# A change to a kernel

A Trainium2 kernel in raw Bass. Each change is traced through the code before it is run; then its result is given, and at the end why.

## The inputs

From the reference program:

~~~python
kernel_name = 'mk_gnn_preln_d2_gnn_r8_1e8d78'
~~~

The reference program's inputs, by name, type and shape:

~~~text
x: float32 [3750, 256]
src: int32 [120000]
dst: int32 [120000]
edge_type_8: int32 [120000]
L0_gnn_conv_weights: float32 [8, 4, 256, 64]
L0_gnn_attn_l: float32 [8, 4, 64]
L0_gnn_attn_r: float32 [8, 4, 64]
L0_gnn_h_bias: float32 [256]
L1_gnn_basis: float32 [4, 256, 256]
L1_gnn_comp: float32 [8, 4]
L1_gnn_loop_w: float32 [256, 256]
L1_gnn_h_bias: float32 [256]
L1_gnn_ln_gamma: float32 [256]
L1_gnn_ln_beta: float32 [256]
~~~

## The kernel

This version passes the check below. Parts that the changes do not touch are left out, as marked.

~~~python
from contextlib import ExitStack
import concourse.bass as bass
import numpy as np
from concourse import mybir
N, E, D, NREL, NH, HD = 3750, 120000, 256, 8, 4, 64
NB = 30
TAIL = N - (NB - 1) * 128
PAIRS = (E + NB * 255) // 256
CH = 2 * PAIRS
G = 32
GROUPS = [(k, min(G, CH - k)) for k in range(0, CH, G)]
KT = -(-CH // 128)
ER, EC = 125, 960
EP = E + 128
ROW0 = D + NH
FAR = 1048576.0
NEG = -1e30
CUT = 1e31
BIG = float(2.0**100)
# ... lines 20 to 23 left out
class Queue:
    def __init__(self, sem, lag=0):
        self.items, self.sem, self.n, self.lag = [], sem, 0, lag
    def __call__(self, fn, *waits):
        if self.lag and self.n >= self.lag:
            waits = (*waits, (self.sem, self.n + 1 - self.lag))
        self.n += 1
        self.items.append((fn, waits, (self.sem, 1)))
        return (self.sem, self.n)
    def quiet(self, fn, *waits):
        self.items.append((fn, waits, None))
    def dma(self, stream, fn, *waits):
        stream[1] += 16
        self.items.append((fn, waits, (stream[0], 16)))
        return (stream[0], stream[1])
    def last(self):
        return (self.sem, self.n)
    def play(self, eng):
        seen = {}
        for fn, waits, inc in self.items:
            for w in waits:
                if w is not None and seen.get(w[0].num, 0) < w[1]:
                    eng.wait_ge(w[0], w[1])
                    seen[w[0].num] = w[1]
            ins = fn(eng)
            if inc is not None:
                ins.then_inc(inc[0], inc[1])
def program(nc, x, src, dst, et, w0, al, ar, hb0, basis, comp, loopw, hb1, gam, bet, out):
    tab0 = nc.dram_tensor("tab0", [NB * 128 * NREL, ROW0], F32).ap()
    tab1 = nc.dram_tensor("tab1", [NB * 128 * NREL, D], F32).ap()
    w1d = nc.dram_tensor("w1d", [128, 18 * 256], F32).ap()
    sdst = nc.dram_tensor("sdst", [EP, 1], F32).ap()
# ... lines 56 to 61 stand in the diff
        def sb(name, shape, dt=F32):
            return ctx.enter_context(nc.sbuf_tensor(name, shape, dt))
        def sem(name):
            return ctx.enter_context(nc.semaphore(name))
        def stream(name):
            return [sem(name), 0]
        X = sb("X", [128, NB, D])
        ACC = sb("ACC", [128, NB * ROW0])
        Z = sb("Z", [128, 2 * G * ROW0])
        FE = Z[:, :].rearrange("p (s k f) -> p s k f", s=2, f=ROW0)
        ST = Z[:, 0:2 * NREL * ROW0].rearrange("p (s r f) -> p s r f", s=2, f=ROW0)
        z0 = 2 * NREL * ROW0
        W0 = Z[:, z0:z0 + 4096].rearrange("p (c n) -> p c n", c=2)
        BAS = Z[:, z0 + 4096:z0 + 6144].rearrange("p (c b o) -> p c b o", c=2, b=4)
        PRD = Z[:, z0 + 6144:z0 + 8192]
        ALR = Z[:, z0 + 8192:z0 + 12288].rearrange("p (a n) -> p a n", a=2)
# ... lines 78 to 93 stand in the diff
        ones = sb("ones", [128, 128])
        k9, n9 = GROUPS[-1]
        sel9 = sb("sel9", [128, 4 * n9])
        rows = sb("rows", [128, 4, D])
        cmp_ = sb("cmp", [128, 32])
        wel = sb("wel", [128, 2, 64])
        st6 = sb("st6", [128, NB, 6])
        mv = sb("mv", [128, NB, 2])
# ... lines 102 to 107 left out
        H0 = sb("H0", [128, 2, D])
        io30 = sb("io30", [128, NB])
        kid = sb("kid", [128, KT])
# ... lines 111 to 118 left out
        t830 = sb("t830", [128, KT, NB])
        bk = sb("bk", [128, KT])
        lo = sb("lo", [128, KT])
        off = sb("off", [128, KT])
        offi = sb("offi", [128, KT], I32)
        bkc = sb("bkc", [128, KT])
        bkt = sb("bkt", [KT, 128])
        b260 = sb("b260", [KT, 128], I32)
        b32 = sb("b32", [KT, 128], I32)
# ... lines 128 to 133 stand in the diff
        DTS = sb("DTS", [128, 128])
        QQ = sb("QQ", [128, 129])
        FW = sb("FW", [128, 128])
        BW = sb("BW", [128, 128])
        MX = sb("MX", [128, 128])
        ZR = sb("ZR", [128, 128])
        EX = sb("EX", [128, 128])
        PK = sb("PK", [128, 4])
# ... lines 142 to 148 stand in the diff
        CC = sb("CC", [128, 2])
        g4 = sb("g4", [1, 8, 4])
        gdl = sb("gdl", [1, 4])
        sp4 = sb("sp4", [1, 4])
        F4 = sb("F4", [128, 4])
        nxi = sb("nxi", [ER, 1], I32)
        nxt = sb("nxt", [ER, 1])
        vio = sb("vio", [1, 1])
        flag = sb("flag", [1, 1], I32)
        qi = TH[0:ER, :, :].rearrange("p k r -> p (k r)").bitcast(I32).rearrange("p (a q) -> p a q", a=2)
        qf_ = ERM[0:ER, 0:16, :].rearrange("p k r -> p (k r)").rearrange("p (a q) -> p a q", a=4)
        qc = sb("qc", [ER, 8])
        qn = sb("qn", [ER, 2], I32)
        qs = FW[0:ER, 0:60].rearrange("p (a n) -> p a n", a=2)
        PB = [ctx.enter_context(nc.psum_tensor(f"PB{i}", [128, 512], F32)) for i in range(8)]
        V, S, P = (Queue(sem(f"s_{n}"), lag=2) for n in ("dve", "act", "pool"))
# ... lines 165 to 170 stand in the diff
        def v(fn, *w):
            return V(fn, V.last(), *w)
        zx = V(lambda e: e.memset(X[:, NB - 1, :], 0.0))
        Y.dma(d_e, lambda e: e.dma_start(DN.bitcast(I32), dst.rearrange("(p c) -> p c", c=EC)))
        Y.dma(d_e, lambda e: e.dma_start(SN.bitcast(I32), src.rearrange("(p c) -> p c", c=EC)))
        zn = V(lambda e: e.memset(nxi[:, :], 1 << 20))
        Y.dma(d_e, lambda e: e.dma_start(nxi[0:ER - 1, :], dst[EC:E].rearrange("(p c) -> p c", c=EC)[:, 0:1]), zn)
        got_e = Y.dma(d_e, lambda e: e.dma_start(TN.bitcast(I32), et.rearrange("(p c) -> p c", c=EC)))
        full = (NB - 1) * 128
        Y.dma(d_x, lambda e: e.dma_start(X[:, 0:NB - 1, :], x[0:full, :].rearrange("(b p) f -> p b f", p=128)))
        got_x = Y.dma(d_x, lambda e: e.dma_start(X[0:TAIL, NB - 1, :], x[full:N, :]), zx)
        wv = w0.rearrange("r h (c p) d -> c p (r h) d", p=128)
        for c in range(2):
            S.dma(d_w, lambda e, c=c: e.dma_start(
                W0[:, c, :].rearrange("p (a d) -> p a d", d=HD), wv[c]))
        for a, t in enumerate((al, ar)):
            got_w = S.dma(d_w, lambda e, a=a, t=t: e.dma_start(
                ALR[:, a, :], t.rearrange("(o r) h d -> o (r h d)", o=1).to_broadcast([128, 2048])))
        for c in range(2):
            S.dma(d_m, lambda e, c=c: e.dma_start(
                BAS[:, c, :, :], basis.rearrange("b (c p) o -> c p b o", p=128)[c]))
        S.dma(d_m, lambda e: e.dma_start(
            cmp_[:, :], comp.rearrange("(o r) b -> o (r b)", o=1).to_broadcast([128, 32])))
        for i, t in enumerate((hb0, hb1, gam, bet)):
            got_m = S.dma(d_m, lambda e, i=i, t=t: e.dma_start(
                rows[:, i, :], t.rearrange("(o n) -> o n", o=1).to_broadcast([128, D])))
        P(lambda e: e.memset(ident[:, :], 0.0))
        P(lambda e: e.memset(sel[:, :, :], 0.0))
        P(lambda e: e.memset(ones[:, :], 1.0))
        P(lambda e: e.memset(zer[:, :], 0.0))
        P(lambda e: e.memset(QQ[:, :], 0.0))
        P(lambda e: e.memset(ACC[:, :], 0.0))
        P(lambda e: e.memset(gdl[:, :], -1.0))
        P(lambda e: e.memset(sp4[:, :], 0.0))
        P(lambda e: e.memset(cnp[:, :], 0.0))
        P(lambda e: e.iota(iob[:, :], [[1, 128]], base=0, channel_multiplier=0,
                           allow_small_or_imprecise_dtypes=True))
        P(lambda e: e.iota(io30[:, :], [[1, NB]], base=0, channel_multiplier=0,
                           allow_small_or_imprecise_dtypes=True))
        c1 = P(lambda e: e.iota(kid[:, :], [[128, KT]], base=0, channel_multiplier=1,
                                allow_small_or_imprecise_dtypes=True))
        P(lambda e: e.affine_select(out=ident[:, :], in_=ident[:, :], compare_op=ALU.not_equal, fill=1.0,
                                    base=0, pattern=[[-1, 128]], channel_multiplier=1), c1)
        consts = P(lambda e: e.affine_select(
# ... lines 215 to 220 stand in the diff
        def norm_scale(after):
            v(lambda e: e.tensor_scalar(ve[:, :], mv[:, :, 1], 1e-5, None, ALU.add), after)
            a = S(lambda e: e.activation(sd[:, :], ve[:, :], ACT.Sqrt), V.last())
            V(lambda e: e.reciprocal(rs[:, :], sd[:, :]), a)
            return v(lambda e: e.scalar_tensor_tensor(nmr[:, :], mv[:, :, 0], -1.0, rs[:, :], ALU.mult, ALU.mult))
        for b in range(NB):
            V(lambda e, b=b: e.bn_stats(st6[:, b, :], X[:, b, :]), got_x if b else got_x)
            v(lambda e, b=b: e.bn_aggr(mv[:, b, :], st6[:, b, :]))
        norm0 = norm_scale(None)
        for a in range(2):
            for c in range(2):
                v(lambda e, a=a, c=c: e.tensor_tensor(PRD, W0[:, c, :], ALR[:, a, :], ALU.mult), got_w)
                got_wel = v(lambda e, a=a, c=c: e.tensor_reduce(
                    wel[:, c, 32 * a:32 * a + 32], PRD.rearrange("p (n d) -> p n d", d=HD), AX, ALU.add))
# ... lines 235 to 237 left out
        def sort_if_needed(e):
            di, dr = qi[:, 1, 0:1], qi[:, 0, 0:ER]
            drf, eq, tree, lower = (qf_[:, i, :] for i in range(4))
            dcf, tot, rank, cnt, new, key, last, pos = (qc[:, i:i + 1] for i in range(8))
# ... lines 242 to 251 left out
            def total(link, to):
                w = 64
                while w:
# ... lines 255 to 257 left out
            def piece(i, second):
                link, done = chain(q_c[second], i * (28 if second else 26))
                e.dma_start(di, dst[bass.ds(i * ER, ER)].rearrange("(p o) -> p o", o=1)).then_inc(q_l[second], 16)
                e.dma_start(dr, dst[bass.ds(i * ER, ER)].rearrange("(o q) -> o q", o=1).to_broadcast([ER, ER]))\
                    .then_inc(q_l[second], 16)
                if second:
                    e.dma_start(key, okey[bass.ds(i * ER, ER)].rearrange("(p o) -> p o", o=1)).then_inc(q_l[second], 16)
                hold(q_l[second], (i + 1) * (48 if second else 32))
                e.indirect_dma_start(cnt, None, place, bass.IndirectOffsetOnAxis(ap=di, axis=0)).then_inc(q_g[second], 16)
# ... lines 267 to 281 left out
                if second:
                    link(e.tensor_tensor(pos, cnt, rank, ALU.add))
                    link(e.tensor_copy(qn[:, 1:2], pos))
                    at = bass.IndirectOffsetOnAxis(ap=qn[:, 1:2], axis=0)
                    e.indirect_dma_start(sdst, at, dcf, None).then_inc(q_p[second], 16)
                    e.indirect_dma_start(skey, at, key, None).then_inc(q_p[second], 16)
# ... lines 288 to 290 left out
            with e.If(e.value_load(flag[0:1, 0:1], min_val=0, max_val=E) > 0):
# ... lines 292 to 312 left out
                e.dma_start(eq[:, 0:ER], rtot.rearrange("(o q) -> o q", o=1).to_broadcast([ER, ER])).then_inc(q_0, 16)
# ... lines 314 to 323 left out
        state = {}
        def edge_steps():
# ... lines 326 to 352 left out
            v(lambda e: e.scalar_tensor_tensor(nbf[:, :], stt[:, 1:NB + 1], 255.0, stt[:, 0:NB], ALU.add, ALU.subtract))
# ... lines 354 to 357 left out
            v(lambda e: e.tensor_tensor(bse[:, :], inc[:, :], nch[:, :], ALU.subtract))
            v(lambda e: e.scalar_tensor_tensor(bse[:, :], bse[:, :], -128.0, stt[:, 0:NB], ALU.mult, ALU.add))
            yield
            kb = kid[:, :].unsqueeze(2).to_broadcast([128, KT, NB])
            def over(t):
                return t[:, :].unsqueeze(1).to_broadcast([128, KT, NB])
            v(lambda e: e.tensor_tensor(t830[:, :, :], over(inc), kb, ALU.is_le))
            v(lambda e: e.tensor_reduce(bk[:, :], t830[:, :, :], AX, ALU.add))
            v(lambda e: e.tensor_tensor(t830[:, :, :], over(io30),
                                        bk[:, :].unsqueeze(2).to_broadcast([128, KT, NB]), ALU.is_equal))
            v(lambda e: e.tensor_tensor(t830[:, :, :], t830[:, :, :], over(bse), ALU.mult))
            v(lambda e: e.tensor_reduce(off[:, :], t830[:, :, :], AX, ALU.add))
            v(lambda e: e.scalar_tensor_tensor(off[:, :], kid[:, :], 128.0, off[:, :], ALU.mult, ALU.add))
            v(lambda e: e.tensor_scalar(off[:, :], off[:, :], float(E), None, ALU.min))
            o = v(lambda e: e.tensor_copy(offi[:, :], off[:, :]))
            v(lambda e: e.tensor_scalar(lo[:, :], bk[:, :], 128.0, None, ALU.mult))
            b_ = v(lambda e: e.tensor_scalar(bkc[:, :], bk[:, :], float(NB - 1), None, ALU.min))
            m = T(lambda e: e.transpose(PB[5][0:KT, 256:384], bkc[:, :], ident[:, :]), b_, consts, state["free5"])
            V(lambda e: e.tensor_copy(bkt[:, :], PB[5][0:KT, 256:384]), m)
            v(lambda e: e.tensor_scalar(b260[:, :], bkt[:, :], float(ROW0), None, ALU.mult))
            state["blocks"] = v(lambda e: e.tensor_scalar(b32[:, :], bkt[:, :], 32.0, None, ALU.mult))
            state["free5"] = V.last()
            yield
            P.quiet(sort_if_needed, state["flag"], stored_d, stored_k)
            for t in range(KT):
                at = bass.IndirectOffsetOnAxis(ap=offi[:, t:t + 1], axis=0)
                P.dma(d_off, lambda e, t=t, at=at: e.indirect_dma_start(TD[:, t, :], None, sdst, at), o, stored_d)
                got = P.dma(d_off, lambda e, t=t, at=at: e.indirect_dma_start(TK[:, t, :], None, skey, at), o, stored_k)
            for _ in range(4):
# ... lines 387 to 392 stand in the diff
                V(lambda e, t=t: e.tensor_copy(DL[:, 128 * t:128 * t + 128], PB[5][:, 256:384]), m1, m2)
                state["free5"] = V(lambda e, t=t: e.tensor_copy(KI[:, 128 * t:128 * t + 128], PB[5][:, 384:512]), m2)
                yield
            state["edges"] = V.last()
        def w1_steps():
            for c in range(2):
                for r in range(NREL):
                    o = PRD[:, 256 * r:256 * r + 256]
                    V(lambda e, c=c, r=r, o=o: e.tensor_scalar(o, BAS[:, c, 0, :], cmp_[:, 4 * r:4 * r + 1], None, ALU.mult),
                      got_m, got_wel, state.get("w1"))
                    for b in range(1, 4):
                        last = v(lambda e, c=c, r=r, b=b, o=o: e.scalar_tensor_tensor(
                            o, BAS[:, c, b, :], cmp_[:, 4 * r + b:4 * r + b + 1], o, ALU.mult, ALU.add))
                    yield
                state["w1"] = Y.dma(d_w1, lambda e, c=c: e.dma_start(w1d[:, 2304 * c:2304 * c + 2048], PRD), last)
        for c in range(2):
            Y.dma(d_w1, lambda e, c=c: e.dma_start(w1d[:, 2304 * c + 2048:2304 * c + 2304],
                                                   loopw.rearrange("(c p) o -> c p o", p=128)[c]))
        def table(layer, wts, got_wts, normed, side=()):
            side = list(side)
            width = ROW0 if layer == 0 else D
            dst_tab = (tab0, tab1)[layer].rearrange("(b p r) f -> b p r f", p=128, r=NREL)
            tr, cp, hh, free, done = {}, {}, {}, {}, {}
            def head(b):
                s = b % 2
                hh[b] = S(lambda e: e.activation(H[:, s, :], X[:, b, :], ACT.Relu, bias=nmr[:, b:b + 1],
                                                 scale=rs[:, b:b + 1]),
                          normed(b), tr.get(b - 2), done.get(b - 2))
                for c in range(2):
                    tr[b] = T(lambda e, c=c: e.transpose(PB[6 + s][:, 128 * c:128 * c + 128],
                                                         H[:, s, 128 * c:128 * c + 128], ident[:, :]),
                              hh[b], consts, cp.get(b - 2))
                cp[b] = V(lambda e: e.tensor_copy(HT[:, s, :], PB[6 + s][:, 0:256]), tr[b], free.get(("mm", b - 2)))
            def body(b):
# ... lines 427 to 435 left out
                for c in range(2):
                    m = T(lambda e, c=c: e.matmul(PB[4][:, 0:n], HT[:, s, 128 * c:128 * c + 128],
                                                  wel[:, c, :] if layer == 0 else wts[:, c, 2048:2304],
                                                  start=(c == 0), stop=(c == 1)), got_wel, free.get((4, b - 1)))
                free[("mm", b)] = m
                for j in range(4):
                    q = (V, V, S, S)[j]
                    o = ST[:, s, 2 * j:2 * j + 2, 0:D]
                    i = PB[j][:, :].rearrange("p (r f) -> p r f", r=2)
                    if q is V:
                        free[(j, b)] = q(lambda e, o=o, i=i: e.tensor_copy(o, i), ms[j], stored.get(b - 2))
                    else:
                        free[(j, b)] = q(lambda e, o=o, i=i: e.activation(o, i, ACT.Copy), ms[j], stored.get(b - 2))
                if layer == 0:
                    V(lambda e: e.tensor_copy(ST[:, s, :, D:ROW0], PB[4][:, 0:32].rearrange("p (r h) -> p r h", h=4)), m)
                    ev = V(lambda e: e.tensor_copy(ERB[:, 32 * b:32 * b + 32], PB[4][:, 32:64]), m)
                    free[(4, b)] = ev
                else:
                    a = ACC[:, ROW0 * b:ROW0 * b + D]
                    V(lambda e: e.tensor_tensor(a, PB[4][:, 0:D], H[:, s, :], ALU.add), m, hh[b])
                    free[(4, b)] = V.last()
                    done[b] = v(lambda e: e.tensor_tensor(a, a, rows[:, 1, :], ALU.add))
                stored[b] = Y.dma(d_tab[s], lambda e: e.dma_start(
                    dst_tab[b], ST[:, s, :, 0:width]), free[(3, b)], V.last())
            stored = {}
            head(0)
            for b in range(NB):
                if b + 1 < NB:
                    head(b + 1)
                body(b)
                if b >= 1:
                    for g in side:
                        next(g, None)
            for g in side:
                for _ in g:
                    pass
# ... lines 472 to 656 stand in the diff
            V(lambda e, b=b, s=s: e.tensor_scalar(dn4[:, s, :], ACC[:, ROW0 * b + D:ROW0 * (b + 1)], 1e-30, None, ALU.max), V.last())
            v(lambda e, s=s: e.reciprocal(rc4[:, s, :], dn4[:, s, :]))
            v(lambda e, a=a, s=s: e.tensor_tensor(H0[:, s, :].rearrange("p (h d) -> p h d", h=4), a,
                                                  rc4[:, s, :].unsqueeze(2).to_broadcast([128, 4, HD]), ALU.mult))
            v(lambda e, s=s: e.tensor_tensor(H0[:, s, :], H0[:, s, :], rows[:, 0, :], ALU.add), got_m)
            v(lambda e, b=b, s=s: e.tensor_tensor(X[:, b, :], X[:, b, :], H0[:, s, :], ALU.add))
            v(lambda e, b=b: e.bn_stats(st6[:, b, :], X[:, b, :]))
            v(lambda e, b=b: e.bn_aggr(mv[:, b, :], st6[:, b, :]))
# ... lines 665 to 678 stand in the diff
            V(lambda e, b=b, a=a: e.bn_stats(st6[:, b, :], a), u)
            v(lambda e, b=b: e.bn_aggr(mv[:, b, :], st6[:, b, :]))
        norm2 = norm_scale(V.last())
        for b in range(NB):
            a = ACC[:, ROW0 * b:ROW0 * b + D]
            u = S(lambda e, a=a, b=b: e.activation(a, a, ACT.Identity, bias=nmr[:, b:b + 1], scale=rs[:, b:b + 1]), norm2)
            w = P(lambda e, b=b: e.tensor_tensor(X[:, b, :], X[:, b, :], rows[:, 3, :], ALU.add), norm1, act_done, V.last(), got_m)
            V(lambda e, a=a: e.tensor_tensor(a, a, rows[:, 2, :], ALU.mult), u)
            o = v(lambda e, a=a, b=b: e.tensor_tensor(X[:, b, :], X[:, b, :], a, ALU.add), w)
            if b % 5 == 4 and b < NB - 1:
                Y.dma(d_out, lambda e, b=b: e.dma_start(
                    out[(b - 4) * 128:(b + 1) * 128, :].rearrange("(b p) f -> p b f", p=128), X[:, b - 4:b + 1, :]), o)
        Y.dma(d_out, lambda e: e.dma_start(out[25 * 128:full, :].rearrange("(b p) f -> p b f", p=128), X[:, 25:NB - 1, :]), o)
        Y.dma(d_out, lambda e: e.dma_start(out[full:N, :], X[0:TAIL, NB - 1, :]), o)
        Y.quiet(lambda e: e.wait_ge(d_out[0], d_out[1]))
        ctx.enter_context(nc.allow_non_contiguous_dma(reason="columns of at most 125 words"))
        block = ctx.enter_context(nc.Block())
        @block.sync
        def _(eng):
            Y.play(eng)
        @block.gpsimd
        def _(eng):
            P.play(eng)
        @block.vector
        def _(eng):
            V.play(eng)
        @block.scalar
        def _(eng):
            S.play(eng)
        @block.tensor
        def _(eng):
            T.play(eng)
# ... lines 711 to 725 left out
~~~

## The check

Each version is built for the chip and then run in the instruction-level simulator with its race detector on. The run must end, and the outputs must be finite and agree with the reference within bounds. A version can fail by a data race, a semaphore race, a deadlock, NaN or inf, wrong values, a read of memory that it has not written, or a refusal by the build. The simulator fills memory that was never written with NaN and refuses most reads of bytes that still belong to an earlier tile. The race detector takes semaphore waits and drains, with what follows from them, as order. Queue order serves between TensorE's matmuls and transposes, except in the row-tile case below; on another engine it does not order a compute instruction's write after an earlier compute instruction's read, whatever the distance. It also counts as data races, when nothing orders them, two engines on one PSUM bank and 32-partition quadrant, reads included; two matmuls from different row tiles of one tiling mode into one bank and quadrant; and two Pool instructions in which different Q7 cores both read or both write the same 16 partitions, the cores being counted from each operand's start partition. A wait on an engine's compute instruction covers its earlier compute instructions. Most reads of SBUF or PSUM bytes last written under another tensor's name are refused, padding included.

## Change 1, to the kernel above

~~~diff
--- before.py
+++ after.py
@@ -56,6 +56,7 @@
     skey = nc.dram_tensor("skey", [EP, 1], F32).ap()
     okey = nc.dram_tensor("okey", [E], F32).ap()
     place = nc.dram_tensor("place", [N, 1], F32).ap()
+    dlt = nc.dram_tensor("dlt", [KT * 128, 128], BF16).ap()
     rtot = nc.dram_tensor("rtot", [ER], F32).ap()
     ctx = ExitStack()
     with ctx:
@@ -78,16 +79,19 @@
         W1 = Z[:, z0:z0 + 18 * 256].rearrange("p (c n) -> p c n", c=2)
         OHZ = sb("OHZ", [128, 2 * G * 128])
         OH = OHZ[:, :].rearrange("p (s k d) -> p s k d", s=2, d=128)
+        DLB = OHZ[:, G * 128:].bitcast(BF16).rearrange("p (s k e) -> p s k e", s=2, e=128)
         DN, SN, TN, KN, JN = (OHZ[0:ER, EC * i:EC * (i + 1)] for i in range(5))
         TK = OHZ[:, 4800:5824].rearrange("p (t e) -> p t e", e=128)
         TL = OHZ[:, 5824:6848].rearrange("p (t e) -> p t e", e=128)
         H = OHZ[:, 6848:7360].rearrange("p (s f) -> p s f", s=2)
         HT = OHZ[:, 7360:7872].rearrange("p (s f) -> p s f", s=2)
-        ERB = sb("ERB", [128, NB * 32])
+        ERB = Z[:, z0 + 8192:z0 + 8192 + NB * 32]
+        ERR = Z[:, z0 + 9216:z0 + 9216 + NB * 32]
+        ER3 = sb("ER3", [128, 3, NB * 32], BF16)
+        idb = sb("idb", [128, 128], BF16)
         DL = sb("DL", [128, KT * 128], BF16)
         KI = sb("KI", [128, KT * 128], I32)
         TD = sb("TD", [128, KT, 128])
-        OHT = sb("OHT", [128, 2, 512])
         iob = sb("iob", [128, 128])
         ident = sb("ident", [128, 128])
         sel = sb("sel", [128, 4, 128])
@@ -128,6 +132,7 @@
         ki7 = sb("ki7", [128, G], I32)
         TH = sb("TH", [128, G, NREL])
         ERM = sb("ERM", [128, G, 32])
+        TLB = ERM[:, 0:16, :].rearrange("p k r -> p (k r)").bitcast(BF16).rearrange("p (t e) -> p t e", e=128)
         ERS = sb("ERS", [128, G * 4])
         EV = sb("EV", [128, G * 4])
         E2 = sb("E2", [128, G * 4])
@@ -142,7 +147,7 @@
         RV = sb("RV", [1, 4, 128])
         cont = sb("cont", [1, 128])
         sing = sb("sing", [1, 128])
-        gate = sb("gate", [1, 128])
+        MK = sb("MK", [1, 4, 128])
         sf = sb("sf", [1, 128])
         tb = sb("tb", [1, 128])
         CF = sb("CF", [1, 2, 128])
@@ -165,6 +170,8 @@
         T, Y = (Queue(sem(f"s_{n}")) for n in ("pe", "sp"))
         d_e, d_x, d_w, d_m = (stream(f"d_{n}") for n in ("edges", "x", "weights", "misc"))
         d_key, d_dst, d_off, d_w1 = (stream(f"d_{n}") for n in ("key", "dst", "off", "w1"))
+        d_dlt = stream("d_dlt")
+        d_dlb = [stream("d_dlb0"), stream("d_dlb1")]
         d_tab = [stream("d_tab0"), stream("d_tab1")]
         d_fe = [stream("d_fe0"), stream("d_fe1")]
         d_out = stream("d_out")
@@ -215,6 +222,7 @@
             out=sel[:, :, :].rearrange("p q (h k) -> p q h k", k=32),
             in_=sel[:, :, :].rearrange("p q (h k) -> p q h k", k=32), compare_op=ALU.not_equal, fill=1.0,
             base=0, pattern=[[-32, 4], [0, 4], [-1, 32]], channel_multiplier=1), c1)
+        V(lambda e: e.tensor_copy(idb[:, :], ident[:, :]), consts)
         V(lambda e: e.tensor_copy(
             sel9[:, :].rearrange("p (h k) -> p h k", h=4),
             sel[:, (k9 // 32) % 4, :].rearrange("p (h k) -> p h k", k=32)[:, :, 0:n9]), consts)
@@ -387,6 +395,8 @@
                 yield
             loc = V(lambda e: e.tensor_tensor(TL[:, :, :], TD[:, :, :],
                                               lo[:, :].unsqueeze(2).to_broadcast([128, KT, 128]), ALU.subtract), got)
+            cl = v(lambda e: e.tensor_copy(TLB[:, :, :], TL[:, :, :]))
+            state["dlt"] = Y.dma(d_dlt, lambda e: e.dma_start(dlt.rearrange("(t p) e -> p t e", p=128), TLB[:, :, :]), cl)
             for t in range(KT):
                 m1 = T(lambda e, t=t: e.transpose(PB[5][:, 256:384], TL[:, t, :], ident[:, :]), loc, state["free5"])
                 m2 = T(lambda e, t=t: e.transpose(PB[5][:, 384:512], TK[:, t, :], ident[:, :]), got, state["free5"])
@@ -472,185 +482,276 @@
             return [stored[NB - 2], stored[NB - 1]], T.last(), S.last()
         state["free5"] = None
         stored, pe_done, act_done = table(0, W0, got_w, lambda b: norm0, [edge_steps(), w1_steps()])
-        ready0 = [*stored, pe_done, act_done, state["w1"], state["edges"], V.last(), (d_key[0], d_key[1]), (d_dst[0], d_dst[1])]
-        def fetch(g, tab, width, waits):
+        for i in range(3):
+            v(lambda e, i=i: e.tensor_copy(ER3[:, i, :], (ERB, ERR, ERR)[i]))
+            if i < 2:
+                v(lambda e, i=i: e.tensor_tensor(ERR, (ERB, ERR)[i], ER3[:, i, :], ALU.subtract))
+        ready0 = [*stored, pe_done, act_done, state["w1"], state["edges"], state["dlt"], V.last(), (d_key[0], d_key[1]), (d_dst[0], d_dst[1])]
+        NG = len(GROUPS)
+        summed = {}
+        def fetch(g, tab, width, *waits):
             k0, n = GROUPS[g]
             for k in range(n):
                 at = bass.IndirectOffsetOnAxis(ap=KI[:, k0 + k:k0 + k + 1], axis=0)
                 t = P.dma(d_fe[g % 2], lambda e, k=k, at=at: e.indirect_dma_start(
-                    FE[:, g % 2, k, 0:width], None, tab, at), *waits)
+                    FE[:, g % 2, k, 0:width], None, tab, at), summed.get((g - 2, k // 8)), *waits)
             return t
-        def onehot(g, *waits):
+        pair_free = [None, None]
+        def block_at(e, table_, k, top):
+            return e.value_load(table_[k // 128:k // 128 + 1, k % 128:k % 128 + 1], min_val=0, max_val=top)
+        def pairs(g, first, end, width, slot, ready):
             k0, n = GROUPS[g]
-            return V(lambda e: e.tensor_tensor(
-                OH[:, g % 2, 0:n, :], DL[:, k0:k0 + n].unsqueeze(2).to_broadcast([128, n, 128]),
-                iob[:, :].unsqueeze(1).to_broadcast([128, n, 128]), ALU.is_equal), *waits)
-        pair_free = [None, None]
-        def gather_sums(g, width, ready):
-            k0, n = GROUPS[g]
-            regs = {}
+            regs, wait = {}, None
             def load(e):
-                for q in range(n // 2):
-                    k = k0 + 2 * q
-                    regs[q] = e.value_load(b260[k // 128:k // 128 + 1, k % 128:k % 128 + 1],
-                                           min_val=0, max_val=(NB - 1) * ROW0)
+                for q in range(first, end):
+                    regs[q] = block_at(e, b260, k0 + 2 * q, (NB - 1) * ROW0)
+            def add(q, m):
+                p = PB[6 + q % 2][:, 0:width]
+                def go(e):
+                    a = ACC[:, bass.ds(regs[q], width)]
+                    return e.tensor_tensor(a, a, p, ALU.add)
+                pair_free[q % 2] = v(go, m)
             V.quiet(load)
-            for q in range(n // 2):
-                p = PB[6 + q % 2][:, 0:width]
+            for q in range(first, end):
                 for i in range(2):
                     k = 2 * q + i
-                    m = T(lambda e, p=p, k=k, i=i: e.matmul(p, OH[:, g % 2, k, :], FE[:, g % 2, k, 0:width],
-                                                            start=(i == 0), stop=(i == 1)),
+                    m = T(lambda e, q=q, k=k, i=i: e.matmul(PB[6 + q % 2][:, 0:width], OH[:, slot, k, :],
+                                                            FE[:, g % 2, k, 0:width], start=(i == 0), stop=(i == 1)),
                           ready(k), pair_free[q % 2])
-                def add(e, q=q, p=p):
-                    a = ACC[:, bass.ds(regs[q], width)]
-                    return e.tensor_tensor(a, a, p, ALU.add)
-                pair_free[q % 2] = v(add, m)
-            return m
-        sums = {}
-        psT = [None, None]
-        erfree = [None]
-        prev = {"exps": None, "rows": None, "w": None}
-        def attend(g, fetched):
+                summed[g, q // 4] = m
+                if wait:
+                    add(*wait)
+                wait = (q, m)
+                yield
+            if wait:
+                add(*wait)
+                yield
+        ps_oh, ps_er = [None, None], None
+        dlb, oht, ohs, scaled, er_done = {}, {}, {}, {}, {}
+        row_free, et_free, cf_free = None, None, None
+        def load_targets(g, *waits):
             k0, n = GROUPS[g]
-            R, s = 4 * n, g % 2
-            oh = onehot(g, sums.get(g - 2), *(ready0 if g == 0 else ()))
-            for q in range(n // 4):
-                for i in range(4):
-                    t = T(lambda e, q=q, i=i: e.transpose(PB[q % 2][:, 128 * i:128 * i + 128], OH[:, s, 4 * q + i, :], ident[:, :]),
-                          oh, psT[q % 2])
-                a = S(lambda e, q=q: e.activation(OHT[:, q % 2, :], PB[q % 2][:, :], ACT.Copy), t, state.get(("oht", q % 2)))
-                psT[q % 2] = a
-                for i in range(0, 4, 2):
-                    k = k0 + 4 * q + i
-                    reg = {}
-                    def load(e, k=k, reg=reg):
-                        reg[0] = e.value_load(b32[k // 128:k // 128 + 1, k % 128:k % 128 + 1],
-                                              min_val=0, max_val=(NB - 1) * 32)
-                    T.quiet(load)
-                    for j in range(2):
-                        kk = 4 * q + i + j
-                        m = T(lambda e, q=q, i=i, j=j, kk=kk, reg=reg: e.matmul(
-                            PB[2 + kk // 16][:, 32 * (kk % 16):32 * (kk % 16) + 32],
-                            OHT[:, q % 2, 128 * (i + j):128 * (i + j) + 128], ERB[:, bass.ds(reg[0], 32)],
-                            start=True, stop=True), a, erfree[0])
-                state[("oht", q % 2)] = m
-            V(lambda e: e.tensor_scalar(ki7[:, 0:n], KI[:, k0:k0 + n], 7, None, ALU.bitwise_and))
+            dlb[g] = Y.dma(d_dlb[g % 2], lambda e: e.dma_start(
+                DLB[:, g % 2, 0:n, :].rearrange("p k e -> p (k e)"),
+                dlt[k0:k0 + n, :].rearrange("(o k) e -> o (k e)", o=1).to_broadcast([128, n * 128])), *waits)
+        def turned(g):
+            n = GROUPS[g][1]
+            d = DLB[:, g % 2, 0:n, :].rearrange("p k e -> p (k e)")
+            oht[g] = V(lambda e: e.tensor_scalar(d, d, kid[:, 0:1], None, ALU.is_equal), dlb[g])
+        def target_scores(g):
+            k0, n = GROUPS[g]
+            for q in range(n // 2):
+                reg = {}
+                T.quiet(lambda e, q=q, reg=reg: reg.update({0: block_at(e, b32, k0 + 2 * q, (NB - 1) * 32)}))
+                for k in (2 * q, 2 * q + 1):
+                    for i in range(3):
+                        m = T(lambda e, k=k, i=i, reg=reg: e.matmul(
+                            PB[2 + k // 16][:, 32 * (k % 16):32 * (k % 16) + 32], DLB[:, g % 2, k, :],
+                            ER3[:, i, bass.ds(reg[0], 32)], start=(i == 0), stop=(i == 2)), oht[g], ps_er)
+                er_done[g, q // 8] = m
+                yield
+        def onehots(g, c):
+            n = GROUPS[g][1]
+            w = min(8, n - c)
+            i = c // 8 % 2
+            p = PB[i][:, :].bitcast(BF16)[:, 0:128 * w]
+            for k in range(w):
+                t = T(lambda e, k=k: e.transpose(p[:, 128 * k:128 * k + 128], DLB[:, g % 2, c + k, :], idb[:, :]),
+                      oht[g], ps_oh[i])
+            ps_oh[i] = S(lambda e: e.activation(OH[:, 0, c:c + w, :].rearrange("p k d -> p (k d)"), p, ACT.Copy), t)
+            for k in range(c, c + w):
+                ohs[g, k] = ps_oh[i]
+            return t
+        def types(g):
+            nonlocal ps_er
+            k0, n = GROUPS[g]
+            V(lambda e: e.tensor_scalar(ki7[:, 0:n], KI[:, k0:k0 + n], 7, None, ALU.bitwise_and), V.last())
             v(lambda e: e.tensor_tensor(TH[:, 0:n, :], ki7[:, 0:n].unsqueeze(2).to_broadcast([128, n, NREL]),
                                         iob[:, 0:NREL].unsqueeze(1).to_broadcast([128, n, NREL]), ALU.is_equal))
             for c in range(0, n, 16):
                 w = min(16, n - c)
-                last = V(lambda e, c=c, w=w: e.tensor_tensor(
+                ps_er = v(lambda e, c=c, w=w: e.tensor_tensor(
                     ERM[:, c:c + w, :].rearrange("p k (r h) -> p (k r) h", h=4),
                     PB[2 + c // 16][:, 0:32 * w].rearrange("p (a h) -> p a h", h=4),
                     TH[:, c:c + w, :].rearrange("p k r -> p (k r)").unsqueeze(2).to_broadcast([128, w * NREL, 4]),
-                    ALU.mult), m, V.last())
-            erfree[0] = last
-            v(lambda e: e.tensor_reduce(ERS[:, 0:R].rearrange("p (k h) -> p k h", h=4),
+                    ALU.mult), er_done[g, c // 16])
+            v(lambda e: e.tensor_reduce(ERS[:, 0:4 * n].rearrange("p (k h) -> p k h", h=4),
                                         ERM[:, 0:n, :].rearrange("p k (r h) -> p k h r", h=4), AX, ALU.add))
+        def head_rows(n):
+            return (lambda t: t.rearrange("p (h k) -> p h k", h=4),
+                    lambda t: t.rearrange("p (h k) -> p h k", h=4)[:, :, 0],
+                    lambda t: t.rearrange("p (h k) -> p h k", h=4)[:, :, n - 1])
+        c0, cgv, g0, m0, fz, fe, fm, s0 = (g4[:, i, :] for i in range(8))
+        def targets(g):
+            nonlocal et_free, row_free
+            k0, n = GROUPS[g]
+            R = 4 * n
+            hk, first, final = head_rows(n)
+            sl = sel[:, (k0 // 32) % 4, :] if n == G else sel9[:, :]
+            d = T(lambda e: e.matmul(PB[4][0:R, 128:256], sl, TD[:, k0 // 128, :], start=True, stop=True), et_free)
+            et_free = V(lambda e: e.tensor_scalar(DTS[0:R, :], PB[4][0:R, 128:256], BIG, None, ALU.mult), d, V.last())
+            v(lambda e: e.tensor_tensor(QQ[0:R, 1:128], DTS[0:R, 0:127], DTS[0:R, 1:128], ALU.subtract))
+            pk = V(lambda e: e.tensor_copy(PK[0:R, 2:4], DTS[0:R, 0:128:127]))
+            for i in (2, 3):
+                t = T(lambda e, i=i: e.transpose(PB[5][0:1, 128 * i:128 * i + R], PK[0:R, i:i + 1], ident[0:R, 0:R]),
+                      pk, row_free)
+            yield
+            row_free = V(lambda e: e.tensor_copy(
+                RV[:, 2:4, 0:R], PB[5][0:1, 256:512].rearrange("p (a r) -> p a r", r=128)[:, :, 0:R]), t)
+            df, dl, co, si = RV[:, 2, 0:R], RV[:, 3, 0:R], cont[:, 0:R], sing[:, 0:R]
+            ga, gb, mf, mb = (MK[:, i, 0:R] for i in range(4))
+            v(lambda e: e.tensor_tensor(hk(co)[:, :, 1:n], hk(df)[:, :, 1:n], hk(dl)[:, :, 0:n - 1], ALU.is_equal))
+            V(lambda e: e.tensor_tensor(first(co), first(df), gdl[:, :], ALU.is_equal))
+            V(lambda e: e.tensor_tensor(si, df, dl, ALU.is_equal))
+            V(lambda e: e.memset(final(gb), -CUT))
+            yield
+            v(lambda e: e.tensor_copy(gdl[:, :], final(dl)))
+            V(lambda e: e.tensor_tensor(ga, co, si, ALU.mult))
+            V(lambda e: e.tensor_tensor(hk(gb)[:, :, 0:n - 1], hk(si)[:, :, 0:n - 1], hk(co)[:, :, 1:n], ALU.mult))
+            V(lambda e: e.tensor_scalar(ga, ga, 1.0, CUT, ALU.subtract, ALU.mult))
+            V(lambda e: e.tensor_scalar(hk(gb)[:, :, 0:n - 1], hk(gb)[:, :, 0:n - 1], 1.0, CUT, ALU.subtract, ALU.mult))
+            yield
+            V(lambda e: e.tensor_scalar(mf, co, 1.0, CUT, ALU.subtract, ALU.mult))
+            V(lambda e: e.tensor_copy(s0, first(ga)))
+            V(lambda e: e.tensor_copy(c0, first(mf)))
+            V(lambda e: e.memset(first(ga), -CUT))
+            v(lambda e: e.tensor_copy(hk(mb)[:, :, 0:n - 1], hk(mf)[:, :, 1:n]))
+            V(lambda e: e.memset(final(CF[:, 1, 0:R]), -CUT), cf_free)
+        def attend(g, fetched):
+            nonlocal et_free, row_free, cf_free
+            k0, n = GROUPS[g]
+            R, s = 4 * n, g % 2
+            hk, first, final = head_rows(n)
             v(lambda e: e.tensor_tensor(EV[:, 0:R].rearrange("p (h k) -> p k h", h=4), FE[:, s, 0:n, D:ROW0],
                                         ERS[:, 0:R].rearrange("p (k h) -> p k h", h=4), ALU.add), fetched)
             ev = v(lambda e: e.scalar_tensor_tensor(E2[:, 0:R], EV[:, 0:R], 0.2, EV[:, 0:R], ALU.mult, ALU.max))
-            m = T(lambda e: e.transpose(PB[4][0:R, 0:128], E2[:, 0:R], ident[:, :]), ev, prev["w"])
-            sl = sel[:, (k0 // 32) % 4, :] if n == G else sel9[:, :]
-            d = T(lambda e: e.matmul(PB[4][0:R, 128:256], sl, TD[:, k0 // 128, :], start=True, stop=True))
-            et_ = PB[4][0:R, 0:128]
-            V(lambda e: e.tensor_scalar(DTS[0:R, :], PB[4][0:R, 128:256], BIG, None, ALU.mult), d)
-            v(lambda e: e.tensor_tensor(QQ[0:R, 1:128], DTS[0:R, 0:127], DTS[0:R, 1:128], ALU.subtract))
+            m = T(lambda e: e.transpose(PB[4][0:R, 0:128], E2[:, 0:R], ident[:, :]), ev, et_free)
+            et_, etr = PB[4][0:R, 0:128], PB[4][0:R, 127::-1]
             qf, qb = QQ[0:R, 0:128], QQ[0:R, 128:0:-1]
-            etr = PB[4][0:R, 127::-1]
-            v(lambda e: e.tensor_tensor_scan(FW[0:R, :], qf, et_, NEG, ALU.add, ALU.max))
+            v(lambda e: e.tensor_tensor(cgv, c0, sp4[:, :], ALU.add))
+            V(lambda e: e.tensor_tensor(g0, s0, sp4[:, :], ALU.add))
+            yield
+            v(lambda e: e.tensor_tensor_scan(FW[0:R, :], qf, et_, NEG, ALU.add, ALU.max), m)
             V(lambda e: e.tensor_tensor_scan(BW[0:R, 127::-1], qb, etr, NEG, ALU.add, ALU.max))
-            V(lambda e: e.tensor_copy(PK[0:R, 2:4], DTS[0:R, 0:128:127]))
             v(lambda e: e.tensor_copy(PK[0:R, 0:1], FW[0:R, 127:128]))
             pk = v(lambda e: e.tensor_copy(PK[0:R, 1:2], BW[0:R, 0:1]))
-            for i in range(4):
+            for i in range(2):
                 t = T(lambda e, i=i: e.transpose(PB[5][0:1, 128 * i:128 * i + R], PK[0:R, i:i + 1], ident[0:R, 0:R]),
-                      pk, prev["rows"])
-            prev["rows"] = V(lambda e: e.tensor_copy(
-                RV[:, :, 0:R], PB[5][0:1, :].rearrange("p (a r) -> p a r", r=128)[:, :, 0:R]), t)
-            def hk(t):
-                return t.rearrange("p (h k) -> p h k", h=4)
-            L, B, df, dl = (RV[:, i, 0:R] for i in range(4))
-            co, si, ga = cont[:, 0:R], sing[:, 0:R], gate[:, 0:R]
+                      pk, row_free)
+            yield
+            row_free = V(lambda e: e.tensor_copy(
+                RV[:, 0:2, 0:R], PB[5][0:1, 0:256].rearrange("p (a r) -> p a r", r=128)[:, :, 0:R]), t)
+            L, B = RV[:, 0, 0:R], RV[:, 1, 0:R]
+            ga, gb, mf, mb = (MK[:, i, 0:R] for i in range(4))
             Fr, Br = CF[:, 0, 0:R], CF[:, 1, 0:R]
-            def first(t):
-                return hk(t)[:, :, 0]
-            def final(t):
-                return hk(t)[:, :, n - 1]
-            c0, cgv, g0, m0, fz, fe, fm = (g4[:, i, :] for i in range(7))
-            v(lambda e: e.tensor_tensor(hk(co)[:, :, 1:n], hk(df)[:, :, 1:n], hk(dl)[:, :, 0:n - 1], ALU.is_equal))
-            V(lambda e: e.tensor_tensor(first(co), first(df), gdl[:, :], ALU.is_equal))
-            v(lambda e: e.tensor_tensor(si, df, dl, ALU.is_equal))
-            v(lambda e: e.tensor_tensor(ga, co, si, ALU.mult))
-            v(lambda e: e.tensor_scalar(ga, ga, 1.0, CUT, ALU.subtract, ALU.mult))
-            v(lambda e: e.tensor_scalar(c0, first(co), 1.0, CUT, ALU.subtract, ALU.mult))
-            v(lambda e: e.tensor_tensor(cgv, c0, sp4[:, :], ALU.add))
-            v(lambda e: e.tensor_tensor(g0, first(ga), sp4[:, :], ALU.add))
             v(lambda e: e.tensor_tensor(first(L), first(L), g0, ALU.max))
-            v(lambda e: e.memset(first(ga), -CUT))
+            V(lambda e: e.tensor_tensor_scan(tb[:, R - 1::-1] if R == 128 else tb[:, 0:R][:, ::-1],
+                                             gb[:, ::-1], B[:, ::-1], NEG, ALU.add, ALU.max))
             v(lambda e: e.tensor_tensor_scan(sf[:, 0:R], ga, L, NEG, ALU.add, ALU.max))
-            V(lambda e: e.tensor_scalar(Fr, co, 1.0, CUT, ALU.subtract, ALU.mult))
-            V(lambda e: e.memset(Br, -CUT))
-            v(lambda e: e.tensor_copy(hk(Br)[:, :, 0:n - 1], hk(Fr)[:, :, 1:n]))
-            v(lambda e: e.tensor_tensor(hk(Fr)[:, :, 1:n], hk(Fr)[:, :, 1:n], hk(sf[:, 0:R])[:, :, 0:n - 1], ALU.add))
-            v(lambda e: e.tensor_copy(first(Fr), cgv))
-            V(lambda e: e.tensor_tensor(hk(ga)[:, :, 0:n - 1], hk(si)[:, :, 0:n - 1], hk(co)[:, :, 1:n], ALU.mult))
-            v(lambda e: e.memset(final(ga), 0.0))
-            v(lambda e: e.tensor_scalar(ga, ga, 1.0, CUT, ALU.subtract, ALU.mult))
-            v(lambda e: e.tensor_tensor_scan(tb[:, R - 1::-1] if R == 128 else tb[:, 0:R][:, ::-1], ga[:, ::-1], B[:, ::-1], NEG, ALU.add, ALU.max))
-            cf = v(lambda e: e.tensor_tensor(hk(Br)[:, :, 0:n - 1], hk(Br)[:, :, 0:n - 1], hk(tb[:, 0:R])[:, :, 1:n], ALU.add))
-            v(lambda e: e.tensor_tensor(m0, cgv, first(tb[:, 0:R]), ALU.max))
-            v(lambda e: e.tensor_tensor(fz, cgv, m0, ALU.subtract))
-            z = v(lambda e: e.tensor_tensor(fz, fz, first(co), ALU.mult))
-            V(lambda e: e.tensor_copy(sp4[:, :], final(sf[:, 0:R])))
-            V(lambda e: e.tensor_copy(gdl[:, :], final(dl)))
+            V(lambda e: e.tensor_tensor(hk(Br)[:, :, 0:n - 1], hk(mb)[:, :, 0:n - 1], hk(tb[:, 0:R])[:, :, 1:n], ALU.add))
+            V(lambda e: e.tensor_copy(first(Fr), cgv))
+            cf = V(lambda e: e.tensor_tensor(hk(Fr)[:, :, 1:n], hk(mf)[:, :, 1:n], hk(sf[:, 0:R])[:, :, 0:n - 1], ALU.add))
             for i in range(2):
                 t = T(lambda e, i=i: e.matmul(PB[4][0:R, 256 + i:257 + i], CF[:, i, 0:R], ones[0:1, 0:1], start=True, stop=True), cf)
-            V(lambda e: e.tensor_copy(CC[0:R, :], PB[4][0:R, 256:258]), t)
+            cf_free = t
+            V(lambda e: e.tensor_tensor(m0, cgv, first(tb[:, 0:R]), ALU.max))
+            V(lambda e: e.tensor_copy(sp4[:, :], final(sf[:, 0:R])))
+            v(lambda e: e.tensor_tensor(fz, cgv, m0, ALU.subtract))
+            z = v(lambda e: e.tensor_tensor(fz, fz, first(cont[:, 0:R]), ALU.mult))
+            yield
+            v(lambda e: e.tensor_copy(CC[0:R, :], PB[4][0:R, 256:258]), t)
             v(lambda e: e.tensor_tensor_scan(FW[0:R, :], qf, et_, CC[0:R, 0:1], ALU.add, ALU.max))
             V(lambda e: e.tensor_tensor_scan(BW[0:R, 127::-1], qb, etr, CC[0:R, 1:2], ALU.add, ALU.max))
             v(lambda e: e.tensor_tensor(MX[0:R, :], FW[0:R, :], BW[0:R, :], ALU.max))
             z2 = v(lambda e: e.tensor_tensor(ZR[0:R, :], et_, MX[0:R, :], ALU.subtract))
             fx = S(lambda e: e.activation(fe, fz, ACT.Exp), z)
-            xr = S(lambda e: e.activation(EX[0:R, :], ZR[0:R, :], ACT.Exp), z2, prev["w"])
+            xr = S(lambda e: e.activation(EX[0:R, :], ZR[0:R, :], ACT.Exp), z2)
             wt = T(lambda e: e.transpose(PB[4][:, 256:256 + R], EX[0:R, :], ident[0:R, 0:R]), xr)
             if g:
                 u = V(lambda e: e.tensor_scalar(fm, fe, 1.0, None, ALU.subtract), fx)
-                t = T(lambda e: e.matmul(PB[4][:, 400:404], OH[0:1, s, 0, :], fm, start=True, stop=True), u)
-                V(lambda e: e.tensor_scalar(F4[:, :], PB[4][:, 400:404], 1.0, None, ALU.add), t)
-                reg = {}
-                def load(e, k=k0, reg=reg):
-                    reg[0] = e.value_load(b260[k // 128:k // 128 + 1, k % 128:k % 128 + 1],
-                                          min_val=0, max_val=(NB - 1) * ROW0)
-                    reg[1] = e.snap(reg[0] + D, min_val=D, max_val=(NB - 1) * ROW0 + D)
-                V.quiet(load)
-                def scale(e, reg=reg):
-                    a = ACC[:, bass.ds(reg[0], D)].rearrange("p (h d) -> p h d", h=4)
-                    return e.tensor_tensor(a, a, F4[:, :].unsqueeze(2).to_broadcast([128, 4, HD]), ALU.mult)
-                def scale4(e, reg=reg):
-                    a = ACC[:, bass.ds(reg[1], 4)]
-                    return e.tensor_tensor(a, a, F4[:, :], ALU.mult)
-                v(scale)
-                V(scale4)
-            V(lambda e: e.tensor_copy(FE[:, s, 0:n, D:ROW0], PB[4][:, 256:256 + R].rearrange("p (h k) -> p k h", h=4)), wt)
-            prev["w"] = V.last()
-            cuts = [(c, min(8, n - c)) for c in range(0, n, 8)]
-            scaled = {}
-            for c, w in cuts:
-                f = FE[:, s, c:c + w, 0:D].rearrange("p k (h d) -> p k h d", h=4)
-                tok = V(lambda e, c=c, w=w, f=f: e.tensor_tensor(
-                    f, f, FE[:, s, c:c + w, D:ROW0].unsqueeze(3).to_broadcast([128, w, 4, HD]), ALU.mult), prev["w"])
-                for k in range(c, c + w):
-                    scaled[k] = tok
-            sums[g] = gather_sums(g, ROW0, lambda k: scaled[k])
-        NG = len(GROUPS)
-        got = {0: fetch(0, tab0, ROW0, ready0)}
+                f = T(lambda e: e.matmul(PB[4][:, 400:404], OH[0:1, 0, 0, :], fm, start=True, stop=True), u, ohs[g, 0])
+            yield
+            if g:
+                v(lambda e: e.tensor_scalar(F4[:, :], PB[4][:, 400:404], 1.0, None, ALU.add), f)
+            et_free = v(lambda e: e.tensor_copy(
+                FE[:, s, 0:n, D:ROW0], PB[4][:, 256:256 + R].rearrange("p (h k) -> p k h", h=4)), wt)
+        def scale_rows(g, c):
+            s, w = g % 2, min(8, GROUPS[g][1] - c)
+            f = FE[:, s, c:c + w, 0:D].rearrange("p k (h d) -> p k h d", h=4)
+            t = V(lambda e: e.tensor_tensor(
+                f, f, FE[:, s, c:c + w, D:ROW0].unsqueeze(3).to_broadcast([128, w, 4, HD]), ALU.mult), et_free)
+            for k in range(c, c + w):
+                scaled[g, k] = t
+        def rescale(g):
+            k0 = GROUPS[g][0]
+            reg = {}
+            def load(e):
+                reg[0] = block_at(e, b260, k0, (NB - 1) * ROW0)
+                reg[1] = e.snap(reg[0] + D, min_val=D, max_val=(NB - 1) * ROW0 + D)
+            def scale(e):
+                a = ACC[:, bass.ds(reg[0], D)].rearrange("p (h d) -> p h d", h=4)
+                return e.tensor_tensor(a, a, F4[:, :].unsqueeze(2).to_broadcast([128, 4, HD]), ALU.mult)
+            def scale4(e):
+                a = ACC[:, bass.ds(reg[1], 4)]
+                return e.tensor_tensor(a, a, F4[:, :], ALU.mult)
+            V.quiet(load)
+            v(scale)
+            V(scale4)
+        def weighted(g, first, end):
+            yield from pairs(g, first, end, ROW0, 0, lambda k: scaled[g, k])
+        def between(g):
+            n = GROUPS[g][1]
+            if g + 1 < NG:
+                turned(g + 1)
+            t = onehots(g, 0)
+            yield
+            before = GROUPS[g - 1][1] if g else 0
+            for c in range(8, G, 8):
+                if c < before:
+                    yield from weighted(g - 1, c // 2, min(c + 8, before) // 2)
+                if c < n:
+                    t = onehots(g, c)
+                    yield
+            if g + 2 < NG:
+                load_targets(g + 2, t)
+            if 1 <= g < NG - 1:
+                got[g + 1] = fetch(g + 1, tab0, ROW0)
+            if g + 1 < NG:
+                yield from target_scores(g + 1)
+        def run(gen, steps=None):
+            while steps is None or steps > 0:
+                if next(gen, gen) is gen:
+                    return
+                if steps is not None:
+                    steps -= 1
+        got = {g: fetch(g, tab0, ROW0, *ready0) for g in range(2)}
+        for g in range(2):
+            load_targets(g, *ready0)
+        turned(0)
+        run(target_scores(0))
+        types(0)
+        run(targets(0))
         for g in range(NG):
+            n = GROUPS[g][1]
+            side = between(g)
+            for _ in attend(g, got[g]):
+                run(side, 5)
+            run(side)
+            scale_rows(g, 0)
+            if g:
+                rescale(g)
+            early = weighted(g, 0, min(8, n) // 2)
+            for c in range(8, n, 8):
+                scale_rows(g, c)
+                run(early, 1)
+            run(early)
             if g + 1 < NG:
-                got[g + 1] = fetch(g + 1, tab0, ROW0, [sums.get(g - 1)])
-            attend(g, got[g])
-        got_w1 = Y.dma(d_w1, lambda e: e.dma_start(W1.rearrange("p c n -> p (c n)"), w1d), sums[NG - 1], V.last(), state["w1"])
+                types(g + 1)
+                run(targets(g + 1))
+        last = GROUPS[NG - 1][1]
+        run(weighted(NG - 1, 4, last // 2))
+        end0 = T.last()
+        got_w1 = Y.dma(d_w1, lambda e: e.dma_start(W1.rearrange("p c n -> p (c n)"), w1d), end0, V.last(), state["w1"])
         for b in range(NB):
             s = b % 2
             a = ACC[:, ROW0 * b:ROW0 * b + D].rearrange("p (h d) -> p h d", h=4)
@@ -665,14 +766,20 @@
         norm1 = norm_scale(V.last())
         stored, pe_done, act_done = table(1, W1, got_w1, lambda b: norm1)
         ready1 = [*stored, pe_done, act_done, V.last()]
-        sums.clear()
-        got = {0: fetch(0, tab1, D, ready1)}
+        def onehot(g, *waits):
+            k0, n = GROUPS[g]
+            return V(lambda e: e.tensor_tensor(
+                OH[:, g % 2, 0:n, :], DL[:, k0:k0 + n].unsqueeze(2).to_broadcast([128, n, 128]),
+                iob[:, :].unsqueeze(1).to_broadcast([128, n, 128]), ALU.is_equal), *waits)
+        summed.clear()
+        got = {0: fetch(0, tab1, D, *ready1), 1: fetch(1, tab1, D, *ready1)}
+        ohc = {g: onehot(g, *ready1) for g in range(2)}
         for g in range(NG):
-            if g + 1 < NG:
-                got[g + 1] = fetch(g + 1, tab1, D, [sums.get(g - 1), *(ready1 if g == 0 else ())])
-            oh = onehot(g, sums.get(g - 2), *(ready1 if g < 2 else ()))
             T.quiet(lambda e: None, got[g])
-            sums[g] = gather_sums(g, D, lambda k, oh=oh: oh)
+            run(pairs(g, 0, GROUPS[g][1] // 2, D, g % 2, lambda k: ohc[g]))
+            if g + 2 < NG:
+                got[g + 2] = fetch(g + 2, tab1, D)
+                ohc[g + 2] = onehot(g + 2, T.last())
         for b in range(NB):
             a = ACC[:, ROW0 * b:ROW0 * b + D]
             u = S(lambda e, a=a: e.activation(a, a, ACT.Gelu), pair_free[0], pair_free[1])
~~~

### Trace

1. Hunks in order.
- DRAM `dlt`, 1024 x 128 BF16.
- `DLB` is a BF16 view of OHZ columns 4096..8191. `ERB` and `ERR` move into Z. `ER3`, `idb` are new; `OHT` is gone.
- `TLB` is a BF16 view of ERM. `MK` replaces `gate`.
- Streams `d_dlt` and `d_dlb[2]`.
- `idb` copy on V after `consts`.
- `cl` and the DMA into `dlt`.
- Layer 0 is rewritten as generators: PB0/1 hold BF16 transposes, PB2/3 scores, PB4 logits, PB5 rows, PB6/7 pair sums. OH uses slot 0 only.
- Layer 1 fetches two groups ahead, and `onehot` moves there.

2. Shapes and space. PAIRS = 127650 // 256 = 498, CH = 996, KT = 8, so there are 32 groups: 31 with n = 32 and group 31 with n = 4. SBUF removed per partition: 3840 + 4096 + 512 = 8448 B; added: 5760 + 256 + 2048 = 8064 B. It shrinks. `TLB` is 512 words = 1024 BF16 = 8 x 128, and `DLB` is 8192 BF16 = 2 x 32 x 128. Both fit.

3. Do the new aliases meet live data? `ERB` is Z 12352..13311, inside the old ALR, whose last reader precedes `got_wel`; the `m` before the ERB write waits `got_wel`. The fetch of g = 1 covers ERB, but `ready0` takes `V.last()` after the ER3 loop. TLB lies over sort scratch; `loc` waits `got`, which Pool issues after the sort. `types(0)` writes ERM behind er_done, oht[0], dlb[0], and dlb[0] waits `state["dlt"]`. DLB lies over TK/TL/H/HT; `load_targets(0)` waits `pe_done`, `act_done`, `V.last()`. These close.

4. Values. `kid[:, 0:1]` is the partition number, so `turned` gives a [target, edge] one-hot. Local targets 0..127 are exact in BF16, and larger ones do not round into that range. ER3 splits the fp32 score into three BF16 parts, with ERR updated twice. The BF16 transpose writes a BF16 output, 8 x 128 x 2 = 2048 B, one bank, in even aligned runs, which the Trainium skill's PSUM page allows for two-byte transposes.

5. V distance-one hazards in `targets`. Lag 2 makes instruction j wait for j-2. `ga` written, two later rescaled; `gb` likewise; `mf` then `s0` then `c0`, distance 2; `memset(first(ga))` is two after the read by `s0`; `mb` is chained. In `attend`, the `tb` scan is two after `row_free`, `sf` is chained, and `cf` comes after both. Clean.

6. Banks 4 and 5. `m` waits `et_free`; the CF matmuls wait `cf`, later on V than the first scans; `wt` waits `xr`, which waits `z2`, the last read of `et_`; `f` waits `u`. The next `d` waits the `et_free` of the FE copy. PB5 goes through `row_free`. PB6/7: `add` of pair q-2 is issued before pair q's matmul takes `pair_free`. Clean.

7. DLB and FE reuse. `load_targets(g + 2, t)` waits the last transpose of g, and the scores of g are earlier on T. `fetch(g + 1)` waits `summed[g - 1, k // 8]`, all set by then. Clean.

8. OH slot 0: is an overwrite ordered after its readers? `onehots(g, c)` writes through S after `t`, a transpose queued after the matmuls of g-1 on the same chunks. A wait on it covers those. Write after read holds.

9. OH slot 0: is a read ordered after its write? Writer: `ps_oh[i] = S(... OH[:, 0, c:c + w, :] ...)`. Reader: the T matmul in `pairs`, waiting `ready(k), pair_free[q % 2]`, with `lambda k: scaled[g, k]`, a V token. `ohs` is consulted only as `ohs[g, 0]` for `f`. So order must come indirectly, through `scaled`, `et_free`, `wt`, `xr`: it covers S instructions queued before `xr`.

10. Count the side calls for a full g. #1 onehots 0; #2-6 weighted pairs 4..7 and the last add; #7 onehots 8; #8-12 pairs 8..11; #13 onehots 16; #14-18 pairs 12..15; #19 onehots 24; #20 DMA, fetch and first scores. `attend` has four yields with five calls each. `fx` and `xr` are queued after the third batch (#11-15). S order is therefore (g,0), (g,8), (g,16), fx, xr, (g,24). The token `xr` does not cover the write of chunks 24..31.

11. Does something else cover it in a middle trip, g = 10? Those chunks are read by pairs 12..15 of group 10, issued in `between(11)`. Before them T queues `onehots(11, 8)`, whose transposes wait `ps_oh[1]`, and that is the S token of (10,24). Ordered by this accident of bank reuse. The first trip, g = 0, has all four onehots in calls #1-4, before `xr`; also ordered.

12. Last trip, group 30 read from `between(31)`. Here n = 4 and before = 32. `if c < n` is false for c = 8, 16, 24, so `onehots(31, 8)` does not exist and T never waits `ps_oh[1]`. `onehots(31, 0)` waits `ps_oh[0]`, the token of (30,16), which is below `xr` of 30. Calls: #1 onehots 0; #2-6 pairs 4..7; #7-11 pairs 8..11; #12-15 pairs 12..15. These all come in the first three batches, before segment four queues `wt` (waits the new `xr`) or `f` (waits `ohs[31, 0]`).

13. Any path through another engine? V's S waits in `attend` are through `fx`, `wt` and `f`, all three queued in segment four of 31. Between (30,24) and pair 12 of group 30, V waits on T, `fetched` and dlb[31]; `fetch(31)` waits summed[29, ..] and dlb[31] was loaded from `between(29)`. `types(31)` waits er_done, T tokens, which cover the transposes feeding S but not the S write. S's lag orders only S. So the T reads of OH chunks 24..31 have no order after the S write. A long real-time gap does not count for the detector.

14. Remaining: layer 1. `T.quiet(lambda e: None, got[g])` makes T wait the fetch; `onehot(g + 2, T.last())` and `summed` guard reuse. `weighted(31, 4, 2)` is empty and harmless.

15. Weighing. Values look right on natural timing and no wait cycle was seen. The one fault is the missing order from S to T at group 30, chunks 24..31, present in the static wait graph, so a detector that takes semaphore waits and drains, with what follows from them, as order should report it. Forecast: a data race on OHZ.

Verdict before the run: it fails with a data race (chance of passing: 10 in 100).

### Result

The version failed with a data race.

~~~text
RaceCondition: Single-core race (core 0)
READ(OHZ) without proper synchronization with prior op WRITE(OHZ) which is Activation instruction #288, but this READ is only synchronized with Activation instructions through #287.
Prior Instruction I-30044 : ACT Activation wait:S[s_act]>=275 out=[dt.float32@OHZ_set+3072:[[8192, 128], [1, 1024]]] in=[dt.bfloat16@PB1_set:[[1024, 128], [1, 1024]], 0, 1, 0] func=ActivationFunctionType.Copy  update:S[s_act]++1
Current Instruction I-49305 :  PE Matmult out=[dt.float32@PB6_set:[[512, 128], [1, 260]]] in=[dt.float32@Z_set+6240:[[16640, 128], [1, 260]], dt.float32@OHZ_set+3072:[[8192, 128], [1, 128]]] start_tensor_calc=True stop_tensor_calc=False tile_size=(128, 128) tile_position=(0, 0)  update:S[s_pe]++1
~~~

## Trying a fix

Step 12 found it. OHZ+3072 is chunk 24, Z+6240 is 24 x 260, PB6 is pair 12. The write waits s_act>=275, so it increments to 277, (30,24); eleven S.dma calls make it #288. #287 is `xr`. The matmul needs `ohs[g, k]` too.

~~~diff
--- before.py
+++ after.py
@@ -518,5 +518,5 @@
                     m = T(lambda e, q=q, k=k, i=i: e.matmul(PB[6 + q % 2][:, 0:width], OH[:, slot, k, :],
                                                             FE[:, g % 2, k, 0:width], start=(i == 0), stop=(i == 1)),
-                          ready(k), pair_free[q % 2])
+                          *ready(k), pair_free[q % 2])
                 summed[g, q // 4] = m
                 if wait:
@@ -699,5 +699,5 @@
             V(scale4)
         def weighted(g, first, end):
-            yield from pairs(g, first, end, ROW0, 0, lambda k: scaled[g, k])
+            yield from pairs(g, first, end, ROW0, 0, lambda k: (scaled[g, k], ohs[g, k]))
         def between(g):
             n = GROUPS[g][1]
@@ -777,5 +777,5 @@
         for g in range(NG):
             T.quiet(lambda e: None, got[g])
-            run(pairs(g, 0, GROUPS[g][1] // 2, D, g % 2, lambda k: ohc[g]))
+            run(pairs(g, 0, GROUPS[g][1] // 2, D, g % 2, lambda k: (ohc[g],)))
             if g + 2 < NG:
                 got[g + 2] = fetch(g + 2, tab1, D)
~~~

Every layer 0 pair matmul now waits for the Activation copy that wrote its chunk. `between(g)` fills `ohs` for all chunks before `weighted(g, ...)` reads it, and each copy depends only on transposes queued earlier on T, so no cycle arises. Layer 1 keeps its single token in a one-element tuple. No space or semaphore is added. The remaining risk is a later race in layer 1 or a value fault that this race hid. Chance of passing: 88 in 100.

The patched version passed the check.

The run confirms that the missing Activation-to-Tensor wait was the one fault the check saw; the patched version was not run on a chip. The patch cures it and keeps the whole change. It gives up the freedom of a pair's matmul to start before its chunk's copy, which was never sound. `ohs[g, c]` on the V instruction of `scale_rows` would also serve.

The forecast's "each copy depends only on transposes queued earlier on T" is false: `lag=2` adds a wait on S, for (30,24) on `fx`, and `oht` stands behind the transposes. Its conclusion that no cycle arises stands, since the run ended.

## Why change 1 failed

The Trainium skill's overview page gives the rule: the engines run in parallel and synchronise only through semaphores, so a reader needs a wait that covers its operand's writer. Before the change V wrote OH, and the later V token for the scaled rows covered that write.

The missing order is therefore real on a chip. Whether the read would ever overtake the copy is a question of timing, not run.

The trace in hindsight. The trace's forecast was right, by the reported cause. Steps 9, 10 and 12 decided it: the lone use of `ohs[g, 0]`, the S order with `xr` before chunks 24..31, and the missing `onehots(31, 8)`.

Step 13 has one false detail: "Between (30,24) and pair 12 of group 30, V waits on T, `fetched` and dlb[31]". `turned(31)` runs in the first call of `between(30)`, so V's wait for `dlb[31]` is queued before that copy. The conclusion stands. Step 1 is also loose in saying that `ERR` moves into Z: only `ERB` moves, and `ERR` is new.

The pass of the patched version leaves the closures of steps 3 to 8 and 14 unchallenged in the simulator. The first race hid no second fault that the check can see.

To carry over. When a buffer's writer moves to another engine, check that each reader waits for the new writer's token, and trace the last, shorter group, where an order lent by bank reuse can vanish because the lending instruction is not issued.
